# A change to a kernel

A Trainium2 kernel in raw Bass. Each change is traced through the code before it is run; then its result is given, and at the end why.

## The inputs

From the reference program:

~~~python
kernel_name = 'mk_seq_preln_d4_jaxref_r8_d32b67'
~~~

The reference program's inputs, by name, type and shape:

~~~text
L0_attn_hidden_states: float32 [2, 1024, 128]
L0_attn_w_attn: float32 [128, 384]
L0_attn_b_attn: float32 [384]
L0_attn_w_proj: float32 [128, 128]
L0_attn_b_proj: float32 [128]
L0_ffn_w_gate: int32 [384, 128]
L0_ffn_w_up: int32 [384, 128]
L0_ffn_w_down: int32 [128, 384]
L1_attn_Wq: float32 [128, 128]
L1_attn_bq: float32 [128]
L1_attn_Wk: float32 [128, 128]
L1_attn_bk: float32 [128]
L1_attn_Wv: float32 [128, 128]
L1_attn_bv: float32 [128]
L1_ffn_base_W: float32 [128, 128]
L1_ffn_base_b: float32 [128]
L1_ffn_shared_A: float32 [16, 128]
L1_ffn_shared_B: float32 [128, 16]
L1_ffn_routed_A: float32 [6, 16, 128]
L1_ffn_routed_B: float32 [6, 128, 16]
L1_ffn_router_W: float32 [6, 128]
L1_ffn_router_b: float32 [6]
L2_attn_Wq: float32 [128, 128]
L2_attn_bq: float32 [128]
L2_attn_Wk: float32 [128, 128]
L2_attn_bk: float32 [128]
L2_attn_Wv: float32 [128, 128]
L2_attn_bv: float32 [128]
L2_attn_Wo: float32 [128, 128]
L2_attn_bo: float32 [128]
L2_ffn_gate_w: float32 [128, 8]
L2_ffn_w1: float32 [8, 128, 256]
L2_ffn_b1: float32 [8, 256]
L2_ffn_w2: float32 [8, 256, 128]
L2_ffn_b2: float32 [8, 128]
L2_ffn_ln_g: float32 [8, 128]
L2_ffn_ln_b: float32 [8, 128]
L3_attn_W_qkv: float32 [128, 3072]
L3_attn_RF: float32 [16, 64, 64]
L3_attn_W_out: float32 [1024, 128]
L3_attn_b_out: float32 [128]
L3_ffn_gate_w: float32 [8, 128]
L3_ffn_w1: float32 [8, 512, 128]
L3_ffn_w2: float32 [8, 128, 512]
L3_ffn_w3: float32 [8, 512, 128]
~~~

## The kernel

This version passes the check below. Parts that the changes do not touch are left out, as marked.

~~~python
import itertools
from contextlib import ExitStack
import numpy as np
import concourse.bass as bass
from concourse import mybir
F32 = mybir.dt.float32
BF16 = mybir.dt.bfloat16
F32R = mybir.dt.float32r
I32 = mybir.dt.int32
ALU = mybir.AluOpType
ACT = mybir.ActivationFunctionType
AX = mybir.AxisListType
P = 128
B, S, D = 2, 1024, 128
T = B * S
NT = T // P
CH = 512
# ... lines 18 to 25 left out
class Norm:
    def __init__(self, nc, m, k, before, biased, counted):
        self.nc, self.m, self.k, self.before, self.biased, self.counted = nc, m, k, before, biased, counted
        self.early = before.early
        self.banks, self.bias_late = (6, 7), False
        self.split, self.splits_before = None, m.splits
# ... lines 32 to 36 left out
    def split_xnT(self):
        self.split = tuple(self.m.rounded.take(name, [P, T], F32R) for name in ("x_high", "x_low"))
        self.m.splits += 1
        return self.split
# ... lines 41 to 46 left out
    def done(self, c):
# ... lines 48 to 57 left out
    def statistics(self, dve, c):
# ... lines 59 to 62 left out
        for t in range(c * TPC, (c + 1) * TPC):
            last = nc.vector.bn_stats(m.stats[:, t, :], m.x[:, t, :])
        last.then_inc(m.ln_var, 1)
        dve.wait_ge(m.ln_var, 2 * self.value(c) - 1)
        for t in range(c * TPC, (c + 1) * TPC):
            last = nc.vector.bn_aggr(m.meanvar[:, t, :], m.stats[:, t, :])
        last.then_inc(m.ln_var, 1)
    def normalise(self, dve, c):
# ... lines 71 to 73 left out
        for t in range(c * TPC, (c + 1) * TPC):
            last = nc.vector.tensor_scalar(m.xn[:, t, :], m.x[:, t, :], m.meanvar[:, t, 0:1],
                                           m.rstd[:, t:t + 1], ALU.subtract, ALU.mult)
        last.then_inc(m.ln_xn, 1)
    def gpsimd(self, pool, bias):
# ... lines 79 to 87 left out
        for c in range(NC):
            if self.split:
                cs = slice(c * CH, (c + 1) * CH)
                high, low = self.split
                pool.wait_ge(m.x_high_set, self.split_value(c))
                nc.gpsimd.tensor_tensor(low[:, cs], m.xnT[:, cs], high[:, cs].bitcast(F32), ALU.subtract).then_inc(m.x_low_set, 1)
            if bias is not None and not self.bias_late:
                self.add_bias(pool, bias, c)
    def add_bias(self, pool, bias, c):
# ... lines 97 to 101 left out
        nc.gpsimd.tensor_tensor(xs, xs, bias.unsqueeze(1).broadcast_to([P, TPC, D]), ALU.add).then_inc(m.biased, 1)
    def wait_xnT(self, pe, c):
# ... lines 104 to 109 left out
        while self.turned < min(c + 2, NC):
# ... lines 111 to 114 left out
            for j in range(TPC):
                last = nc.tensor.transpose(m.ps[:, self.banks[n % len(self.banks)], j * P:(j + 1) * P], m.xn[:, n * TPC + j, :], m.ident[:, :])
            last.then_inc(m.ln_turned, 1)
            self.turned += 1
        pe.wait_ge(m.ln_xnT, self.value(c))
        if self.split:
            pe.wait_ge(m.x_low_set, self.split_value(c))
    def copy_xnT(self, act, c):
        nc, m = self.nc, self.m
        while self.copied < min(c + 1, NC):
            n = self.copied
            act.wait_ge(m.ln_turned, self.value(n))
            nc.scalar.activation(m.xnT[:, n * CH:(n + 1) * CH], m.ps[:, self.banks[n % len(self.banks)], :], ACT.Copy).then_inc(m.ln_xnT, 1)
            if self.split:
                act.wait_ge(m.ln_xnT, self.value(n))
                nc.scalar.activation(self.split[0][:, n * CH:(n + 1) * CH], m.xnT[:, n * CH:(n + 1) * CH], ACT.Copy).then_inc(m.x_high_set, 1)
            self.copied += 1
def l0_attn(nc, m, A, sem, sb, norm):
    H, HD, PAD, GH = 16, 8, 32, 4
    G = H // GH
    UNITS = B * G
    TB = S // P
    QC = S // CH
    SLOTS_Q, SLOTS_K = (0, 0, 0, 1, 1, 2), (0, 1, 2, 1, 0, 0)
    RUNS = [[(0, 0, 1, 3), (1, 3, 1, 2), (2, 5, 1, 1)], [(0, 0, 1, 1), (0, 4, 1, 2), (1, 1, 2, 2), (2, 2, 1, 1)]]
    STACKED = HD * len(SLOTS_Q)
    HALF = 64
    LONG = STACKED + 3
    SCALE = HD ** -0.5
    BUFS, RING, LAG = 3, 6, 3
    w = sb("l0a_w", [P, 3, D])
    wo = sb("l0a_wo", [P, D])
    bqk = sb("l0a_bqk", [P, 2])
    bv = sb("l0a_bv", [P, D])
    weight = sb("l0a_weight", [P, S])
    identb = sb("l0a_identb", [P, P], BF16)
    before = sb("l0a_before", [P, 2, P], BF16)
    parts = sb("l0a_parts", [P, 3, 2, 2 * CH], BF16)
    vones = sb("l0a_vones", [P, NT, H, HD + 1])
    qs = sb("l0a_qs", [P, BUFS, 2, S], BF16)
    ks = sb("l0a_ks", [P, BUFS, 2, S], BF16)
    negmax = sb("l0a_negmax", [P, 2, 2, GH, TB])
    nrest = sb("l0a_nrest", [P, GH, TB])
    nparts = sb("l0a_nparts", [P, 2, TB, GH * 3], BF16)
    mrows = sb("l0a_mrows", [GH * 3, 2, S], BF16)
    ring = sb("l0a_ring", [P, RING - 1, GH, CH])
# ... lines 161 to 168 stand in the diff
    v_ones, cleared, tails_in = sem("l0a_v_ones"), sem("l0a_cleared"), sem("l0a_tails_in")
    p_mm, high_set, rest_set, mid_set, low_set = (sem(f"l0a_{n}") for n in ("p_mm", "high_set", "rest_set", "mid_set", "low_set"))
    v_mm, v_set = sem("l0a_v_mm"), sem("l0a_v_set")
# ... lines 172 to 178 stand in the diff
    GROUPS = [(qc, kt) for qc in range(QC) for kt in range(TB - 1, TPC * qc - 1, -1)]
    NG = len(GROUPS)
    LAST = [max(n for n, g in enumerate(GROUPS) if g[0] == qc) for qc in range(QC)]
    PIECES = [(i, pair, j) for i in range(TB) for pair in range(2) for j in range(0, S - i * P, CH)]
    NP = len(PIECES)
    def probs(g):
        i = g % RING
        return m.xnT[:, :].rearrange("p (h n) -> p h n", h=GH) if i == 0 else ring[:, i - 1, :, :]
    def width(n):
        qc, kt = GROUPS[n]
        return min(CH, P * (kt + 1) - CH * qc)
    def piece_width(n):
        i, _, j = PIECES[n]
        return min(CH, S - i * P - j)
    HALVES = 2 * NG
    def window(u):
        return (0, HALVES - 10) if u == 1 else ((u - 1) * HALVES - 10, (u - 1) * HALVES + HALVES - 10)
    def pieces_at():
        at = {}
        for u in range(1, UNITS):
            first, end = window(u)
            span = [2 * width(h // 2 % NG) + 300 for h in range(first, end)]
            cost = [2 * piece_width(n) + 150 for n in range(NP)]
            n = spent = gone = 0
            for h, t in zip(range(first, end), span):
                gone += t
                while n < NP and (spent + cost[n] / 2) * sum(span) <= gone * sum(cost):
                    at.setdefault(h, []).append((u, n))
                    spent += cost[n]
                    n += 1
            assert n == NP
# ... lines 210 to 227 stand in the diff
    def schedule():
        yield from (("max", 0, n) for n in range(NP))
        yield from ((what, 0, 0) for what in ("split", "turn_max", "take_max"))
        due = {}
        for u in range(UNITS):
            for n in range(NG):
# ... lines 234 to 240 stand in the diff
                    for what, late in (("take_num", 1), ("turn_num", 3), ("divide", 4)):
                        due.setdefault(at + 2 * LAG + late, []).append((what, u, LAST.index(n)))
            if u:
                for what, late in (("split", 0), ("turn_max", 1), ("take_max", 2)):
                    due.setdefault(window(u)[1] + late, []).append((what, u, 0))
        for at, pieces in PIECES_AT.items():
            due[at][1:1] = [("max", u, n) for u, n in pieces]
        for at in sorted(due):
            yield from due[at]
    def sync(sp):
# ... lines 251 to 253 left out
        sp.dma_start(bv[:, :], A["L0_attn_bv"].broadcast_to([P, D])).then_inc(w_in, 16)
        sp.dma_start(weight[:, :], A["L0_attn_weight"]).then_inc(w_in, 16)
        sp.dma_start(identb[:, :], A["L0_attn_ident"]).then_inc(w_in, 16)
        sp.dma_start(before[:, :, :], A["L0_attn_before"]).then_inc(w_in, 16)
        ones = A["L0_attn_tail"][STACKED:LONG, :].unsqueeze(1).broadcast_to([LONG - STACKED, 2, S])
        for buf in range(BUFS):
            for e in range(2):
                sp.dma_start(ks[HALF * e + STACKED:HALF * e + LONG, buf, :, :], ones).then_inc(tails_in, 16)
        for c in range(NC):
            for j in range(2):
                sp.wait_ge(low_set, 2 * c + j + 1)
                for part, slot, step, n in RUNS[j]:
                    dst = scratch[j, slot:slot + step * (n - 1) + 1:step, :, c * CH:(c + 1) * CH].rearrange("s f t -> f s t")
                    src = parts[:, part, j, c % 2 * CH:(c % 2 + 1) * CH].unsqueeze(1).broadcast_to([P, n, CH])
                    sp.dma_start(dst, src).then_inc(parts_out[c // QC], 16)
            if c == QC - 1:
                for u in range(BUFS):
# ... lines 271 to 276 left out
    def maxima(sp, u):
        sp.wait_ge(mrows_set, u + 1)
        for h in range(GH):
            rows = qs[HALF * (h % 2) + STACKED:HALF * (h % 2) + LONG, u % BUFS, h // 2, :]
            sp.dma_start(rows, mrows[3 * h:3 * h + 3, u % 2, :]).then_inc(mrows_in[u % BUFS], 16)
    def stack(sp, u):
        b, g = divmod(u, G)
        sp.wait_ge(parts_out[b], OUT)
        if u >= BUFS:
            sp.wait_ge(s_mm, 2 * HALVES * (u - BUFS + 1))
        for j, to in enumerate((qs, ks)):
            src = scratch[j].rearrange("s (r h) t -> (s r) h t", h=H)
            for e in range(2):
                first = g * GH + e
# ... lines 291 to 313 stand in the diff
            norm.wait_xnT(pe, c)
            for j in range(2):
                n = 2 * c + j
                if n >= 4:
                    pe.wait_ge(rest_set, n - 3)
                nc.tensor.matmul(m.ps[:, n % 4, :], w[:, j, :], m.xnT[:, c * CH:(c + 1) * CH], start=True, stop=True).then_inc(p_mm, 1)
            if c:
                pe.wait_ge(v_set, c)
            for t in range(c * TPC, (c + 1) * TPC):
                mm = nc.tensor.matmul(m.ps[:, 4, t % TPC * P:(t % TPC + 1) * P], m.xnT[:, t * P:(t + 1) * P], w[:, 2, :], start=True, stop=True)
# ... lines 324 to 326 left out
        pe.wait_ge(tails_in, 16 * 2 * BUFS)
        def scores_by_query(u, n):
            i, pair, j = PIECES[n]
            k = u * NP + n
            if n == 0:
                pe.wait_ge(stack_in[u % BUFS], STACK * (u // BUFS + 1))
# ... lines 333 to 335 left out
            wd = piece_width(n)
            for e in range(2):
                rows = slice(HALF * e, HALF * e + STACKED)
                mm = nc.tensor.matmul(m.ps[:, bank + e, 0:wd], qs[rows, u % BUFS, pair, i * P:(i + 1) * P],
                                      ks[rows, u % BUFS, pair, i * P + j:i * P + j + wd], start=True, stop=(j > 0), skip_group_check=True)
            if j == 0:
                for e in range(2):
                    mm = nc.tensor.matmul(m.ps[:, bank + e, 0:P], identb[:, :], before[:, 0, :], start=False, stop=True, skip_group_check=True)
            mm.then_inc(a_mm, 1)
        in_bank7 = {"num": 0, "max": 0}
        def turn_maxima(u, _):
# ... lines 347 to 349 left out
            in_bank7["max"] += 1
            for i in range(TB):
                mm = nc.tensor.transpose(m.ps7b[0:GH * 3, i * P:(i + 1) * P], nparts[:, u % 2, i, :], identb[:, :])
            mm.then_inc(n_turned, 1)
        def scores_by_key(u, at):
            n, p = at
            qc, kt = GROUPS[n]
            h = u * HALVES + 2 * n + p
            if n == 0 and p == 0:
# ... lines 359 to 380 stand in the diff
                else:
                    pe.wait_ge(cleared, 1)
            for h in range(GH):
                mm = nc.tensor.matmul(m.ps[PAD * h:PAD * h + HD + 1, 6, 0:wd], vones[:, b * TB + kt, u % G * GH + h, :],
                                      probs(u * NG + n)[:, h, 0:wd], start=(kt == TB - 1), stop=(n == LAST[qc]), skip_group_check=True)
            mm.then_inc(pv_mm, 1)
        def turn_numerators(u, qc):
            k = u * QC + qc
            pe.wait_ge(num_out, k + 1)
# ... lines 390 to 393 left out
            for j in range(TPC):
                mm = nc.tensor.transpose(m.ps[:, 7, j * P:(j + 1) * P], numT[:, k % 2, j * P:(j + 1) * P], m.ident[:, :])
            mm.then_inc(num_turned, 1)
        do = {"max": scores_by_query, "turn_max": turn_maxima, "exp": scores_by_key, "times_v": times_v, "turn_num": turn_numerators}
        for what, u, n in schedule():
            if what in do:
                do[what](u, n)
        pe.wait_ge(max_set, NP * UNITS)
        for c in range(NC):
            pe.wait_ge(o_set, min(UNITS * QC, (c // QC + 1) * G * QC))
            for j in range(TPC):
                mm = nc.tensor.transpose(m.ps[:, c, j * P:(j + 1) * P], o[:, c * TPC + j, :], m.ident[:, :])
# ... lines 406 to 411 left out
    def scalar(act):
        def high(n):
# ... lines 414 to 418 left out
            nc.scalar.activation(parts[:, 0, n % 2, cs], m.ps[:, n % 4, :], ACT.Identity, bias=bqk[:, n % 2:n % 2 + 1]).then_inc(high_set, 1)
        def mid(n):
            cs = slice(n // 2 % 2 * CH, (n // 2 % 2 + 1) * CH)
            act.wait_ge(rest_set, n + 1)
            nc.scalar.activation(parts[:, 1, n % 2, cs], rest[:, n % 2, :], ACT.Copy).then_inc(mid_set, 1)
        high(0)
        for n in range(2 * NC):
            if n + 1 < 2 * NC and n + 1 != 2 * QC:
                high(n + 1)
# ... lines 428 to 433 stand in the diff
            wd = width(n)
            if g >= RING:
                act.wait_ge(pv_mm, g - RING + 1)
            for e in range(2):
                act.wait_ge(s_mm, 2 * (2 * g + p) + e + 1)
                nc.scalar.activation(probs(g)[:, 2 * p + e, 0:wd], m.ps[:, 4 + e, 0:wd], ACT.Exp, scale=SCALE).then_inc(exps, 1)
        def take_numerators(u, qc):
            k = u * QC + qc
            act.wait_ge(pv_mm, u * NG + LAST[qc] + 1)
            if k >= 2:
                act.wait_ge(num_turned, k - 1)
            nc.scalar.activation(numT[:, k % 2, :], m.ps[:, 6, :], ACT.Copy).then_inc(num_out, 1)
        def take_maxima(u, _):
            act.wait_ge(n_turned, u + 1)
            nc.scalar.activation(mrows[:, u % 2, :], m.ps7b[0:GH * 3, :], ACT.Copy).then_inc(mrows_set, 1)
        do = {"exp": exp, "take_num": take_numerators, "take_max": take_maxima}
        for what, u, n in schedule():
            if what in do:
                do[what](u, n)
        for c in range(NC):
# ... lines 454 to 456 left out
            nc.scalar.activation(oT, m.ps[:, c, :], ACT.Copy).then_inc(oT_set, 1)
    def vector(dve, after):
        def left_of_high(n):
# ... lines 460 to 464 left out
            nc.vector.scalar_tensor_tensor(out=rest[:, n % 2, :], in0=m.ps[:, n % 4, :], scalar=bqk[:, n % 2:n % 2 + 1],
                                           in1=parts[:, 0, n % 2, cs], op0=ALU.add, op1=ALU.subtract).then_inc(rest_set, 1)
        left_of_high(0)
        for n in range(2 * NC):
# ... lines 469 to 472 left out
            if n % 2:
                dve.wait_ge(v_mm, c + 1)
                dve.wait_ge(v_ones, 1)
                nc.vector.tensor_tensor(vones[:, c * TPC:(c + 1) * TPC, :, 0:HD], m.ps[:, 4, :].rearrange("p (t h e) -> p t h e", h=H, e=HD),
                                        bv[:, :].rearrange("p (h e) -> p h e", e=HD).unsqueeze(1).broadcast_to([P, TPC, H, HD]), ALU.add).then_inc(v_set, 1)
            dve.wait_ge(mid_set, n + 1)
            nc.vector.tensor_tensor(parts[:, 2, n % 2, cs], rest[:, n % 2, :], parts[:, 1, n % 2, cs], ALU.subtract).then_inc(low_set, 1)
# ... lines 480 to 483 left out
        def maximum(u, n):
# ... lines 485 to 488 left out
            nc.vector.tensor_reduce(negmax[:, u % 2, j // CH, 2 * pair:2 * pair + 2, i], m.ps[:, bank:bank + 2, 0:piece_width(n)], AX.X, ALU.max,
                                    negate=True).then_inc(max_set, 1)
        def split_maxima(u, _):
# ... lines 492 to 501 left out
            nc.vector.tensor_tensor(nrest[:, :, :], mine, part(0), ALU.subtract).then_inc(nsplit, 1)
            dve.wait_ge(nsplit, 4 * u + 3)
            nc.vector.tensor_copy(part(1), nrest[:, :, :]).then_inc(nsplit, 1)
            dve.wait_ge(nsplit, 4 * u + 4)
            nc.vector.tensor_tensor(part(2), nrest[:, :, :], part(1), ALU.subtract).then_inc(nparts_set, 1)
        def divide(u, qc):
            k = u * QC + qc
            b, g = divmod(u, G)
            dve.wait_ge(num_turned, k + 1)
            turned = m.ps[:, 7, :].rearrange("p (t h e) -> p t h e", h=GH, e=PAD)
            r = rec[:, k % 2, :].rearrange("p (t h) -> p t h", h=GH)
            nc.vector.reciprocal(r, turned[:, :, :, HD]).then_inc(rec_set, 1)
            dve.wait_ge(rec_set, k + 1)
# ... lines 515 to 525 stand in the diff
        for c in range(NC):
            dve.wait_ge(y_mm, c + 1)
            dve.wait_ge(m.biased, norm.biased_value(c))
            xs = m.x[:, c * TPC:(c + 1) * TPC, :]
            nc.vector.tensor_tensor(xs, m.ps[:, c, :].rearrange("p (j d) -> p j d", d=D), xs, ALU.add).then_inc(x_done, 1)
            after(dve, c)
    return Part([(x_done, norm.done(c)) for c in range(NC)], tensor=tensor, vector=vector, scalar=scalar, gpsimd=gpsimd, sync=sync,
                before_norm={"gpsimd": set_ones}, bias="L0_attn_b_proj")
def l0_ffn(nc, m, A, sem, sb, norm):
    F = 384
    FT = F // P
    SCALE = 1.0 / 127.0
# ... lines 538 to 548 left out
    def dequantise(dve):
        dve.wait_ge(w_in, w_all)
        nc.vector.tensor_scalar(w[:, :, :], wi[:, :, :], SCALE, None, ALU.mult).then_inc(w_scaled, 1)
    def tensor(pe):
# ... lines 553 to 561 left out
        def down(c):
            if c >= 2:
                pe.wait_ge(x_done, norm.done(c - 2))
            for f in range(FT):
                pe.wait_ge(h_done, c * FT + f + 1)
                for j in range(TPC):
                    mm = nc.tensor.matmul(m.ps[:, 4 + c % 2, j * P:(j + 1) * P], hT[:, c % 2, f, j * P:(j + 1) * P],
                                          w[:, 2, f * P:(f + 1) * P], start=(f == 0 and j == 0), stop=(f == FT - 1), skip_group_check=True)
# ... lines 570 to 596 left out
    return Part([(x_done, norm.done(c)) for c in range(NC)], tensor=tensor, vector=vector, scalar=scalar, sync=sync,
                before_norm={"vector": dequantise})
def l1_attn(nc, m, A, sem, sb, norm):
    H, HD = 16, 8
    HB = NT // 2
    SCALE = HD ** -0.5
# ... lines 603 to 618 left out
    step, exps, x_done = sem("l1a_step"), sem("l1a_exps"), sem("l1a_x_done")
    ORDER = [t for half in range(2) for pos in range(2) for t in range(pos * HB + half * TPC, pos * HB + half * TPC + TPC)]
    def sync(sp):
# ... lines 622 to 626 left out
        sp.dma_start(bias[:, 0, :], A["L1_attn_bkv"][0:1, :].broadcast_to([P, D])).then_inc(w_in, 16)
        sp.dma_start(bias[:, 1, :], A["L1_attn_bkv"][1:2, :].broadcast_to([P, D])).then_inc(w_in, 16)
        sp.dma_start(bias[:, 4, :], A["L1_attn_bkv"][1:2, :].broadcast_to([P, D])).then_inc(w_in, 16)
    def widen(dve):
        dve.wait_ge(w_in, w_all)
        for j in range(2):
            ins = nc.vector.tensor_copy(bwide[:, j, :], bcol[:, j:j + 1].broadcast_to([P, P]))
# ... lines 634 to 641 left out
    def take_rotated(act):
        act.wait_ge(rot_mm, 1)
        nc.scalar.activation(w[:, 2:4, :].rearrange("p a b -> p (a b)"), m.ps[:, 0, 0:2 * P], ACT.Copy)
        nc.scalar.activation(bias[:, 2:4, :].rearrange("p a b -> p (a b)"), m.ps[:, 0, 2 * P:4 * P], ACT.Copy).then_inc(rot_set, 1)
    def tensor(pe):
        pe.wait_ge(rot_set, 1)
        for n, t in enumerate(ORDER):
# ... lines 649 to 652 left out
            width = 2 * D if t < HB else 3 * D
            nc.tensor.matmul(m.ps[:, n % 4, 0:width], m.xnT[:, t * P:(t + 1) * P], cols, start=True, stop=True).then_inc(mm_done, 1)
    def scalar(act):
        norm.copy_xnT(act, NC - 1)
        for half in range(2):
            act.wait_ge(step, STEPS * half + 4)
            nc.scalar.activation(ex[:, :, :], sc[:, :, :], ACT.Exp, scale=SCALE).then_inc(exps, 1)
    STEPS = 11
    def vector(dve, after):
# ... lines 662 to 671 left out
        for half in range(2):
# ... lines 673 to 683 left out
            then(nc.vector.tensor_tensor(sc[:, :, :], sc[:, :, :], mx[:, :].unsqueeze(1).broadcast_to([P, 2, TPC * H]), ALU.subtract))
# ... lines 685 to 688 left out
            dve.wait_ge(exps, half + 1)
# ... lines 690 to 692 left out
            weight = lambda j: ex[:, j, :].rearrange("p (t h) -> p t h", h=H).unsqueeze(3).broadcast_to([P, TPC, H, HD])
            split = lambda a: a.rearrange("p t (h e) -> p t h e", e=HD)
# ... lines 695 to 704 left out
def l1_ffn(nc, m, A, sem, sb, norm):
# ... lines 706 to 720 left out
    h_mm, step, exps = sem("l1f_h_mm"), sem("l1f_step"), sem("l1f_exps")
    h_set, turned, hT_set = sem("l1f_h_set"), sem("l1f_turned"), sem("l1f_hT_set")
    y_mm, x_done = sem("l1f_y_mm"), m.x_done
    def sync(sp):
        for dst, name in ((wa, "L1_ffn_wa"), (wb, "L1_ffn_wb"), (base, "L1_ffn_base")):
            sp.dma_start(dst[:, :], A[name]).then_inc(w_in, 16)
        sp.dma_start(rb[:, :], A["L1_ffn_rb"].broadcast_to([P, E])).then_inc(w_in, 16)
    def tensor(pe):
# ... lines 729 to 736 left out
        for c in range(NC + 1):
# ... lines 738 to 744 left out
            if c:
                b = c - 1
                pe.wait_ge(hT_set, b + 1)
                if b >= 2:
                    pe.wait_ge(x_done, norm.done(b - 2))
# ... lines 750 to 755 left out
    def scalar(act):
        norm.copy_xnT(act, NC - 1)
        act.wait_ge(step, STEP_D)
        nc.scalar.activation(e_[:, :, :], e_[:, :, :], ACT.Exp).then_inc(exps, 1)
        for c in range(NC):
# ... lines 761 to 763 left out
            nc.scalar.activation(hT[:, c % 2, :], m.ps[0:HID, 4 + c % 2, :], ACT.Copy).then_inc(hT_set, 1)
    STEP_D = 3 + RANK_STEPS
    def vector(dve, after):
# ... lines 767 to 787 left out
        dve.wait_ge(exps, 1)
# ... lines 789 to 811 left out
def l2_attn(nc, m, A, sem, sb, norm):
    H, HD = 16, 8
    G = H // 4
    PAD = 32
# ... lines 816 to 825 left out
    low, expd = (early[:, n * 2 * CH:(n + 1) * 2 * CH].rearrange("p (a b) -> p a b", a=2) for n in range(2))
# ... lines 827 to 831 left out
    at = sb("l2a_at", [P, 2, G, 4 * P])
# ... lines 833 to 842 left out
    qm_set, a_mm, a_set, s_mm, s_set = (sem(f"l2a_{n}") for n in ("qm_set", "a_mm", "a_set", "s_mm", "s_set"))
# ... lines 844 to 846 left out
    def sync(sp):
# ... lines 848 to 850 left out
        sp.dma_start(bv[:, :], A["L2_attn_bv"].broadcast_to([P, D])).then_inc(w_in, 16)
# ... lines 852 to 859 left out
    def gpsimd(pool):
        pool.wait_ge(own_set, 1)
        for t in range(NT):
# ... lines 863 to 866 left out
            nc.gpsimd.tensor_tensor(qm[:, t % 2, :, :], phi[:, 0, t * P:(t + 1) * P].unsqueeze(1).broadcast_to([P, 4, P]),
                                    own[:, :].unsqueeze(2).broadcast_to([P, 4, P]), ALU.mult).then_inc(qm_set, 1)
            if 1 <= t <= NC:
                norm.add_bias(pool, m.bias_of["L2_attn_bo"], t - 1)
    def tensor(pe):
# ... lines 872 to 895 left out
        def scores(t):
            pe.wait_ge(qm_set, t + 1)
            for g in range(G):
                if t:
                    pe.wait_ge(a_set, G * (t - 1) + g + 1)
                rows = slice(PAD * g, PAD * (g + 1))
                nc.tensor.matmul(m.ps[:, g, :], phi[rows, 1, t * P:(t + 1) * P], qm[rows, t % 2, :, :], start=True, stop=True).then_inc(a_mm, 1)
        def add_state(t):
            if t:
                pe.wait_ge(s_set, t)
            nc.tensor.matmul(m.ps[:, 7, 0:H * VW], ktok[:, t, :], vpad[:, t, :, 0:VW], start=(t % TB == 0), stop=True,
                             skip_group_check=True).then_inc(s_mm, 1)
        def numerators(t):
# ... lines 909 to 915 left out
            for g in range(G):
                pe.wait_ge(a_set, G * t + g + 1)
                for j in range(4):
                    mm = nc.tensor.matmul(m.ps[PAD * j:PAD * (j + 1), 4, g * P:(g + 1) * P], vpad[:, t, 4 * g + j, :],
                                          at[:, t % 2, g, j * P:(j + 1) * P], start=(t % TB == 0 and g == 0), stop=(g == G - 1),
                                          skip_group_check=True)
# ... lines 922 to 929 left out
        def project(c):
            pe.wait_ge(o_set, (c + 1) * TPC)
            if c:
                pe.wait_ge(x_done, norm.done(c - 1))
# ... lines 934 to 952 left out
    def scalar(act):
# ... lines 954 to 960 left out
        for c in range(NC):
            act.wait_ge(k_turned, c + 1)
            nc.scalar.activation(ktok[:, c * TPC:(c + 1) * TPC, :].rearrange("p t d -> p (t d)"), m.ps[:, 5, :], ACT.Copy).then_inc(ktok_set, 1)
        def oT_copy(c):
            act.wait_ge(o_turned, c + 1)
            nc.scalar.activation(oT[:, :], m.ps[:, 6, :], ACT.Copy).then_inc(oT_set, 1)
        for t in range(NT):
# ... lines 968 to 970 left out
            nc.scalar.activation(numT[:, t % 2, :], m.ps[:, 4, :], ACT.Copy).then_inc(n_out, 1)
# ... lines 972 to 974 left out
    def vector(dve, after):
        def lower(n):
# ... lines 977 to 979 left out
            nc.vector.tensor_scalar(low[:, n % 2, :], m.ps[:, n % 4, :], bqk[:, n % 2:n % 2 + 1], 0.0, ALU.add, ALU.min).then_inc(lowered, 1)
# ... lines 981 to 983 left out
        for n in range(2 * NC):
            if n + 1 < 2 * NC:
                lower(n + 1)
            if n % 2:
# ... lines 988 to 991 left out
                nc.vector.tensor_tensor(vpad[:, ts, :, 0:HD], m.ps[:, 4, :].rearrange("p (t h e) -> p t h e", h=H, e=HD),
                                        bv[:, :].rearrange("p (h e) -> p h e", e=HD).unsqueeze(1).broadcast_to([P, TPC, H, HD]), ALU.add).then_inc(v_set, 1)
# ... lines 994 to 1000 left out
        def mask_scores(t):
            if t >= 2:
                dve.wait_ge(n_mm, t - 1)
            for g in range(G):
                dve.wait_ge(a_mm, G * t + g + 1)
                nc.vector.tensor_tensor(at[:, t % 2, g, :].rearrange("p (j q) -> p j q", q=P), m.ps[:, g, :].rearrange("p (j q) -> p j q", q=P),
                                        causal[:, :].unsqueeze(1).broadcast_to([P, 4, P]), ALU.mult).then_inc(a_set, 1)
        def mask_state(t):
            dve.wait_ge(s_mm, t + 1)
            nc.vector.tensor_tensor(state[:, (t + 1) % 2, :, 0:VW], m.ps[:, 7, 0:H * VW].rearrange("p (h e) -> p h e", e=VW),
                                    hmask[:, :].unsqueeze(2).broadcast_to([P, H, VW]), ALU.mult).then_inc(s_set, 1)
        def divide(t):
# ... lines 1013 to 1018 left out
            nc.vector.tensor_tensor(o[:, t, :].rearrange("p (h e) -> p h e", e=HD), turned[:, :, 0:HD],
                                    rec[:, t % 2, :].unsqueeze(2).broadcast_to([P, H, HD]), ALU.mult).then_inc(o_set, 1)
# ... lines 1021 to 1038 left out
def l2_ffn(nc, m, A, sem, sb, norm):
# ... lines 1040 to 1060 left out
    logits, step, exps = sem("l2f_logits"), sem("l2f_step"), sem("l2f_exps")
# ... lines 1062 to 1067 left out
    def sync(sp):
        sp.dma_start(gate[:, :], A["L2_ffn_gate_w"]).then_inc(small_in, 16)
        sp.dma_start(lnb[:, :], A["L2_ffn_ln_b"]).then_inc(small_in, 16)
        sp.dma_start(b2[:, :, :].rearrange("p e d -> p (e d)"), A["L2_ffn_b2"].broadcast_to([P, E * D])).then_inc(small_in, 16)
        sp.dma_start(lng[:, :, :].rearrange("p e d -> p (e d)"), A["L2_ffn_ln_g"].broadcast_to([P, E * D])).then_inc(small_in, 16)
# ... lines 1073 to 1137 left out
    def scalar(act):
        norm.copy_xnT(act, NC - 1)
        act.wait_ge(step, 2 + RANK_STEPS)
        nc.scalar.activation(gap[:, :], gap[:, :], ACT.Exp).then_inc(exps, 1)
        def turn(c):
            act.wait_ge(turned, c + 1)
            nc.scalar.activation(wteT[:, c * CH:(c + 1) * CH], m.ps[0:E, 6 + c % 2, :], ACT.Copy).then_inc(wteT_set, 1)
# ... lines 1145 to 1165 left out
    def gpsimd(pool):
# ... lines 1167 to 1169 left out
        def add_b2(i, k):
            c = k % NC
            nc.gpsimd.tensor_tensor(xb[:, k % 4, :, :], m.xn[:, c * TPC:(c + 1) * TPC, :],
                                    b2[:, expert(i, k), :].broadcast_to([P, TPC, D]), ALU.add).then_inc(xb_done, 1)
# ... lines 1174 to 1176 left out
        def body(i, k, n, last=False):
# ... lines 1178 to 1193 left out
        last = E // 2 - 1
        for k in range(UNROLL):
            body(last, k, None, last=(k >= UNROLL - 2))
        for k in (UNROLL - 2, UNROLL - 1):
            pool.wait_ge(zn_done, last * UNROLL + (k + 1))
            times_g(last, k)
    def vector(dve, after):
# ... lines 1201 to 1212 left out
        dve.wait_ge(exps, 1)
# ... lines 1214 to 1239 left out
        def shift(i, k, last=False):
# ... lines 1241 to 1280 left out
def l3_attn(nc, m, A, sem, sb, norm):
# ... lines 1282 to 1285 left out
    sb("rounded", [P, ROUNDED])
# ... lines 1287 to 1293 left out
    rows = sb("l3a_rows", [P, 2])
# ... lines 1295 to 1306 left out
    recip, high, rest = (phik[:, n // 2, n % 2 * CH:(n % 2 + 1) * CH] for n in range(3))
# ... lines 1308 to 1313 left out
    s_mm = sem("l3a_s_mm")
# ... lines 1315 to 1324 left out
    N_REC = 7
# ... lines 1326 to 1329 left out
    def sync(sp):
# ... lines 1331 to 1334 left out
        sp.dma_start(rows[:, :], A["L3_attn_rows"]).then_inc(w_in, 16)
# ... lines 1336 to 1342 left out
    def tensor(pe):
# ... lines 1344 to 1357 left out
        def phi_k_xn(n):
# ... lines 1359 to 1365 left out
            if t == TB - 1:
                mm.then_inc(s_mm, 1)
# ... lines 1368 to 1396 left out
        def normaliser(c):
# ... lines 1398 to 1402 left out
            for r in range(RT):
                g = 32 * (r % 4)
                mm = nc.tensor.matmul(m.ps[g:g + 32, 2, :], knorm[:, b, r, :], phiq[:, c % 2, r, :], start=(r < 4), stop=(r >= 4),
                                      skip_group_check=True)
# ... lines 1407 to 1420 left out
        def finish(c):
            pe.wait_ge(n_rec, N_REC * (c + 1))
            pe.wait_ge(tail_act, 2 * (c // (NC // B)) + 2)
            if c:
                pe.wait_ge(x_done, norm.done(c - 1))
# ... lines 1426 to 1448 left out
    def scalar(act):
        for n in range(4):
            act.wait_ge(prod, n + 1)
            nc.scalar.activation(wrf_high[:, 4 * n:4 * n + 4, :].rearrange("p a b -> p (a b)"), m.ps[:, n, :], ACT.Copy).then_inc(prod_high, 1)
    def low_products(dve):
        dve.wait_ge(w_in, w_all)
        nc.vector.tensor_copy(sel[:, :, :], sel_in).then_inc(sel_set, 1)
        for n in range(4):
            dve.wait_ge(prod_high, n + 1)
            flat = lambda a: a[:, 4 * n:4 * n + 4, :].rearrange("p a b -> p (a b)")
            nc.vector.tensor_tensor(flat(wrf_low), m.ps[:, n, :], flat(wrf_high).bitcast(F32), ALU.subtract).then_inc(prod_low, 1)
    def scalar_main(act):
        def s_copy(b):
            act.wait_ge(s_mm, b + 1)
# ... lines 1463 to 1479 left out
        def tail_copy(b, dst, n):
            act.wait_ge(tail_mm, n)
            nc.scalar.activation(dst.rearrange("p (a b) c -> p a (b c)", a=2), m.ps[:, 6:8, :], ACT.Copy).then_inc(tail_act, 1)
# ... lines 1483 to 1494 left out
    def vector(dve, after):
        def knorms(b):
            dve.wait_ge(s_out, b + 1)
            nc.vector.tensor_tensor(knorm[:, b, :, :], kmask[:, :, :], s_sb[:, b, :, D:SW].broadcast_to([P, RT, 32]), ALU.mult).then_inc(knorm_set, 1)
        def mask_kv(b):
            dve.wait_ge(tail_mm, 3 * b + 2)
            nc.vector.tensor_tensor(kv[:, :, :], m.ps[:, 6:8, :].rearrange("p a (b c) -> p (a b) c", c=P),
                                    blocks[:, :].unsqueeze(1).broadcast_to([P, RT, P]), ALU.mult).then_inc(tail_dve, 1)
        def reciprocals(c, step):
            done = N_REC * c
# ... lines 1505 to 1512 left out
            elif step == 5:
                dve.wait_ge(n_rec, done + 4)
                nc.vector.tensor_copy(high.bitcast(F32R), recip).then_inc(n_rec, 1)
                nc.vector.tensor_scalar(rest, recip, rows[:, 1:2], None, ALU.mult).then_inc(n_rec, 1)
            elif step == 6:
                if c >= 2:
                    dve.wait_ge(b_mm, (c - 1) * RT)
                dve.wait_ge(n_rec, done + 6)
                nc.vector.scalar_tensor_tensor(out=rn[:, c % 2, :], in0=high, scalar=rows[:, 0:1], in1=rest, op0=ALU.mult, op1=ALU.add).then_inc(n_rec, 1)
# ... lines 1522 to 1545 left out
def l3_ffn(nc, m, w_dram, gate_dram, sem, sb, sb_late, norm):
# ... lines 1547 to 1566 left out
    PIECES = 4
    SPLIT_AT = {(1, 2): 0, (2, 0): 1, (2, 2): 2, (3, 0): 3}
    exps = sem("l3f_exps")
# ... lines 1570 to 1584 left out
    def tensor(pe):
        pe.wait_ge(gate_in, gate_all)
        for t in range(NT):
            if t % TPC == 0:
                norm.wait_xnT(pe, t // TPC)
            last = nc.tensor.matmul(m.ps[:, 5, t * E:(t + 1) * E], m.xnT[:, t * P:(t + 1) * P], gate[:, :], start=True, stop=True)
        last.then_inc(logits, 1)
# ... lines 1592 to 1607 left out
        def down(i, k):
            u, c = divmod(k, NC)
            pe.wait_ge(y_done, i * (2 * NC) + (k + 1))
            for f in range(FT):
                pe.wait_ge(h_done, i * (2 * NC * FT) + (k * FT + f + 1 + 2))
                for j in range(TPC):
                    last = nc.tensor.matmul(m.ps[:, 4 + k % 2, j * P:(j + 1) * P], hT[:, k % 2, f, j * P:(j + 1) * P],
                                            w[:, u, W2 + f * P:W2 + (f + 1) * P], start=(f == 0 and j == 0),
                                            stop=(f == FT - 1), skip_group_check=True)
            last.then_inc(down_done, 1)
# ... lines 1618 to 1626 left out
    def scalar(act):
        def split_w(u, q):
            nc.scalar.activation(w_high[:, u, columns(q)], w[:, u, columns(q)], ACT.Copy).then_inc(w_high_set, 1)
# ... lines 1630 to 1635 left out
        def routing_exps():
            act.wait_ge(shifted, 1)
            nc.scalar.activation(e1[:, :, :], d1[:, :, :], ACT.Exp, scale=-1.0).then_inc(exps, 1)
            act.wait_ge(shifted, 2)
            nc.scalar.activation(e2[:, :, :], d2[:, :, :], ACT.Exp, scale=-1.0).then_inc(exps, 1)
        def body(i, last, first=False):
# ... lines 1642 to 1656 left out
    def vector(dve, after):
        dve.sem_inc(h_done, 2)
        dve.sem_inc(y_done, 2)
        def low(out, whole, high, done):
            return nc.vector.tensor_tensor(out, whole, high.bitcast(F32), ALU.subtract).then_inc(done, 1)
# ... lines 1662 to 1673 left out
        def distances():
            nc.vector.tensor_tensor(d1[:, :, :], bc(r.first[:, :]), L[:, :, :], ALU.subtract).then_inc(shifted, 1)
# ... lines 1676 to 1684 left out
        def weights():
            dve.wait_ge(exps, 2)
# ... lines 1687 to 1706 left out
        def outputs(i, k):
# ... lines 1708 to 1710 left out
            for j in range(TPC):
                t = c * TPC + j
                last = nc.vector.scalar_tensor_tensor(out=m.x[:, t, :], in0=m.ps[:, 4 + k % 2, j * P:(j + 1) * P],
                                                      scalar=wte[:, t, bass.ds(i * 2 + u, 1)], in1=m.x[:, t, :],
                                                      op0=ALU.mult, op1=ALU.add)
            last.then_inc(y_done, 1)
        def body(i, last, first=False):
# ... lines 1718 to 1770 left out
class Arena:
    def __init__(self, area):
        self.area, self.used = area, 0
    def fresh(self):
        self.used = 0
        return self.take
    def take(self, name, shape, dt=F32):
        size = {F32: 4, F32R: 4, I32: 4, BF16: 2}[dt]
        words = (int(np.prod(shape[1:])) * size + 31) // 32 * 8
        assert self.used + words <= self.area.shape[1], (name, self.used, words)
        flat = self.area[0:shape[0], self.used:self.used + words]
        self.used += words
        flat = (flat if dt in (F32, F32R) else flat.bitcast(dt))[:, 0:int(np.prod(shape[1:]))]
        if len(shape) == 2:
            return flat
        names = "abcd"[:len(shape) - 1]
        return flat.rearrange(f"p ({' '.join(names)}) -> p {' '.join(names)}", **{n: k for n, k in zip(names[1:], shape[2:])})
def program(nc, A, out, parts):
    with ExitStack() as ctx:
        def sb(name, shape, dt=F32):
            return ctx.enter_context(nc.sbuf_tensor(name, shape, dt))
        def sem(name):
            return ctx.enter_context(nc.semaphore(name))
        m = Memory()
        m.ps = ctx.enter_context(nc.psum_tensor("ps", [P, 8, 512], F32))
# ... lines 1796 to 1801 left out
        m.ident = sb("ident", [P, P])
# ... lines 1803 to 1817 left out
        with nc.sbuf_tensor("arena0", [P, ARENAS[0]], F32) as area0:
            arenas[0] = Arena(area0)
        m.rounded = Arena(sb("rounded", [P, ROUNDED], F32R))
# ... lines 1821 to 1845 left out
        last = built[-1][1]
# ... lines 1847 to 1851 left out
        def _(sp):
# ... lines 1853 to 1855 left out
            sp.dma_start(m.ident[:, :], A["ident"]).then_inc(m.consts_in, 16)
            sp.dma_start(m.descending[:, :], A["descending"]).then_inc(m.consts_in, 16)
            for n, name in enumerate(BIASES):
                m_bias = m.bias[:, n, :]
                sp.dma_start(m_bias, A[name].broadcast_to([P, D])).then_inc(m.consts_in, 16)
# ... lines 1861 to 1867 left out
            for c in range(NC):
                sp.wait_ge(*last.ready[c])
# ... lines 1870 to 1872 left out
        def _(pe):
# ... lines 1874 to 1879 left out
        def _(dve):
# ... lines 1881 to 1886 left out
        def _(act):
# ... lines 1888 to 1892 left out
        def _(pool):
# ... lines 1894 to 1902 left out
def layouts(a):
# ... lines 1904 to 1923 left out
    before = np.where(np.tril(np.ones((P, P)), -1) > 0, -1e30, 0)
# ... lines 1925 to 1972 left out
    rows = np.zeros((4, 32, 2), np.float32)
# ... lines 1974 to 1991 left out
~~~

## The check

Each version is built for the chip and then run in the instruction-level simulator with its race detector on. The run must end, and the outputs must be finite and agree with the reference within bounds. A version can fail by a data race, a semaphore race, a deadlock, NaN or inf, wrong values, a read of memory that it has not written, or a refusal by the build. The simulator fills memory that was never written with NaN and refuses most reads of bytes that still belong to an earlier tile.

## Change 1, to the kernel above

~~~diff
--- before.py
+++ after.py
@@ -161,8 +161,13 @@
     numT = sb("l0a_numT", [P, 2, CH])
     rest = numT
     rec = sb("l0a_rec", [P, 2, TPC * GH])
+    logw = ring[:, 0, :, :].rearrange("p h n -> p (h n)")[:, 0:S]
     o = m.xn
     oT = numT[:, 0, :]
+    sb("rounded", [P, 2 * S + P])
+    m.rounded.fresh()
+    log_high, log_low = (m.rounded.take(f"l0a_log_{n}", [P, S], F32R) for n in ("high", "low"))
+    identr = m.rounded.take("l0a_identr", [P, P], F32R)
     scratch = A["scratch"]
     parts_out = [sem(f"l0a_parts_out{b}") for b in range(B)]
     w_in, w_all = norm.loads(7)
@@ -172,7 +177,8 @@
     stack_in = [sem(f"l0a_stack_in{n}") for n in range(BUFS)]
     mrows_in = [sem(f"l0a_mrows_in{n}") for n in range(BUFS)]
     a_mm, max_set, nsplit, nparts_set, n_turned, mrows_set = (sem(f"l0a_{n}") for n in ("a_mm", "max_set", "nsplit", "nparts_set", "n_turned", "mrows_set"))
-    s_mm, exps, weighed_v, weighed_p = (sem(f"l0a_{n}") for n in ("s_mm", "exps", "weighed_v", "weighed_p"))
+    s_mm, exps, weighed = (sem(f"l0a_{n}") for n in ("s_mm", "exps", "weighed"))
+    log_steps = sem("l0a_log_steps")
     pv_mm, num_out, num_turned, rec_set, o_set = (sem(f"l0a_{n}") for n in ("pv_mm", "num_out", "num_turned", "rec_set", "o_set"))
     o_turned, oT_set, y_mm = (sem(f"l0a_{n}") for n in ("o_turned", "oT_set", "y_mm"))
     x_done = m.x_done
@@ -210,18 +216,13 @@
         return at
     PIECES_AT = pieces_at()
     def shares():
-        by_pool, pool, dve = set(), 0.0, 0.0
+        by_pool, pool, gone = set(), 0.0, 0.0
         for h in range(UNITS * HALVES):
-            dve += sum(150 + 1.04 * 2 * piece_width(n) for _, n in PIECES_AT.get(h, ()))
-            u, n = divmod(h // 2, NG)
-            if h % HALVES == 0:
-                dve += 4000
-            k = 2 * width(n)
-            if pool + 100 + 2.45 * k <= dve + 160 + 1.2 * k:
+            k = 2 * width(h // 2 % NG)
+            gone += 1.8 * k
+            if pool <= gone:
                 by_pool.add(h)
                 pool += 100 + 2.45 * k
-            else:
-                dve += 160 + 1.2 * k
         return by_pool
     BY_POOL = shares()
     POOL_COUNT = list(itertools.accumulate(h in BY_POOL for h in range(UNITS * HALVES)))
@@ -234,7 +235,6 @@
                 for p in range(2):
                     at = 2 * (u * NG + n) + p
                     due.setdefault(at, []).insert(0, ("exp", u, (n, p)))
-                    due.setdefault(at + 2, []).append(("weigh", u, (n, p)))
                 at = 2 * (u * NG + n)
                 due.setdefault(at + 2 * LAG + 1, []).append(("times_v", u, n))
                 if n in LAST:
@@ -291,23 +291,31 @@
                 sp.dma_start(to[HALF * e:HALF * e + STACKED, u % BUFS, :, :],
                              src[:, first:first + 3:2, b * S:(b + 1) * S]).then_inc(stack_in[u % BUFS], 16)
     STACK, OUT = 16 * 4, 16 * QC * (len(RUNS[0]) + len(RUNS[1]))
-    def weigh(eng, engine, u, n, p, done):
+    def weight_at(n):
         qc, kt = GROUPS[n]
+        return CH * qc - P * kt + S - P
+    def weigh(pool, u, n, p):
         h = u * HALVES + 2 * n + p
         k = width(n)
         e = probs(u * NG + n)[:, 2 * p:2 * p + 2, 0:k]
-        at = CH * qc - P * kt + S - P
-        eng.wait_ge(exps, 2 * h + 2)
-        engine.tensor_tensor(e, e, weight[:, at:at + k].unsqueeze(1).broadcast_to([P, 2, k]), ALU.mult).then_inc(done, 1)
+        at = weight_at(n)
+        pool.wait_ge(exps, 2 * h + 2)
+        nc.gpsimd.tensor_tensor(e, e, weight[:, at:at + k].unsqueeze(1).broadcast_to([P, 2, k]), ALU.mult).then_inc(weighed, 1)
     def set_ones(pool):
         nc.gpsimd.memset(vones[:, :, :, HD:HD + 1], 1.0).then_inc(v_ones, 1)
     def gpsimd(pool):
         pool.wait_ge(w_in, w_all)
+        pool.wait_ge(log_steps, 1)
+        nc.gpsimd.tensor_scalar(logw, weight[:, :], 1e-30, None, ALU.max).then_inc(log_steps, 1)
+        pool.wait_ge(log_steps, 3)
+        nc.gpsimd.tensor_scalar(logw, logw, 1 / SCALE, None, ALU.mult).then_inc(log_steps, 1)
+        pool.wait_ge(log_steps, 5)
+        nc.gpsimd.tensor_tensor(log_low, logw, log_high.bitcast(F32), ALU.subtract).then_inc(log_steps, 1)
         for u in range(UNITS):
             for n in range(NG):
                 for p in range(2):
                     if u * HALVES + 2 * n + p in BY_POOL:
-                        weigh(pool, nc.gpsimd, u, n, p, weighed_p)
+                        weigh(pool, u, n, p)
     def tensor(pe):
         pe.wait_ge(w_in, w_all)
         for c in range(NC):
@@ -359,22 +367,34 @@
                 pe.wait_ge(mrows_in[u % BUFS], 16 * GH * (u // BUFS + 1))
             wd = width(n)
             diagonal = kt // TPC == qc
+            with_log = h not in BY_POOL
             for e in range(2):
                 rows = slice(HALF * e, HALF * e + LONG)
                 if h:
                     pe.wait_ge(exps, 2 * h - 1 + e)
                 mm = nc.tensor.matmul(m.ps[:, 4 + e, 0:wd], ks[rows, u % BUFS, p, kt * P:(kt + 1) * P],
-                                      qs[rows, u % BUFS, p, CH * qc:CH * qc + wd], start=True, stop=not diagonal, skip_group_check=True)
+                                      qs[rows, u % BUFS, p, CH * qc:CH * qc + wd], start=True, stop=not (diagonal or with_log), skip_group_check=True)
+                if not (diagonal or with_log):
+                    mm.then_inc(s_mm, 1)
+            if with_log:
+                pe.wait_ge(log_steps, 6)
+            for e in range(2):
+                if with_log:
+                    at = weight_at(n)
+                    nc.tensor.matmul(m.ps[:, 4 + e, 0:wd], identr, log_high[:, at:at + wd], start=False, stop=False, skip_group_check=True)
+                    mm = nc.tensor.matmul(m.ps[:, 4 + e, 0:wd], identr, log_low[:, at:at + wd], start=False, stop=not diagonal, skip_group_check=True)
                 if diagonal:
                     mm = nc.tensor.matmul(m.ps[:, 4 + e, wd - P:wd], identb[:, :], before[:, 1, :], start=False, stop=True, skip_group_check=True)
-                mm.then_inc(s_mm, 1)
+                if diagonal or with_log:
+                    mm.then_inc(s_mm, 1)
         def times_v(u, n):
             b = u // G
             qc, kt = GROUPS[n]
             wd = width(n)
-            done = POOL_COUNT[u * HALVES + 2 * n + 1]
-            pe.wait_ge(weighed_p, done)
-            pe.wait_ge(weighed_v, u * HALVES + 2 * n + 2 - done)
+            last = u * HALVES + 2 * n + 1
+            pe.wait_ge(weighed, POOL_COUNT[last])
+            if last not in BY_POOL or last - 1 not in BY_POOL:
+                pe.wait_ge(exps, 2 * (last if last not in BY_POOL else last - 1) + 2)
             if kt == TB - 1:
                 if u * QC + qc:
                     pe.wait_ge(num_out, u * QC + qc)
@@ -428,6 +448,12 @@
             mid(n)
             if n + 1 == 2 * QC:
                 high(n + 1)
+        nc.scalar.activation(identr, m.ident[:, :], ACT.Copy).then_inc(log_steps, 1)
+        act.wait_ge(log_steps, 2)
+        nc.scalar.activation(logw, logw, ACT.Ln).then_inc(log_steps, 1)
+        act.wait_ge(log_steps, 4)
+        nc.scalar.activation(log_high, logw, ACT.Copy).then_inc(log_steps, 1)
+        act.wait_ge(log_steps, 6)
         def exp(u, at):
             n, p = at
             g = u * NG + n
@@ -515,11 +541,7 @@
             t0 = b * TB + qc * TPC
             nc.vector.tensor_tensor(o[:, t0:t0 + TPC, g * GH * HD:(g + 1) * GH * HD].rearrange("p t (h e) -> p t h e", e=HD),
                                     turned[:, :, :, 0:HD], r.unsqueeze(3).broadcast_to([P, TPC, GH, HD]), ALU.mult).then_inc(o_set, 1)
-        def weigh_mine(u, at):
-            n, p = at
-            if u * HALVES + 2 * n + p not in BY_POOL:
-                weigh(dve, nc.vector, u, n, p, weighed_v)
-        do = {"max": maximum, "split": split_maxima, "weigh": weigh_mine, "divide": divide}
+        do = {"max": maximum, "split": split_maxima, "divide": divide}
         for what, u, n in schedule():
             if what in do:
                 do[what](u, n)
~~~

### Trace

1. Diff by hunk.
 - Hunk 1: `logw` is a view of the first 1024 floats of `ring[:, 0]`. `sb("rounded", [P, 2 * S + P])` is reserved after all the other tiles. `m.rounded.fresh()` is followed by takes of `log_high`, `log_low` and `identr`.
 - Hunk 2: `weighed_v` and `weighed_p` become `weighed`; `log_steps` is new.
 - Hunk 3: `shares` changes which halves go to GpSimd.
 - Hunk 4: the "weigh" items leave the schedule.
 - Hunk 5: `weigh` is for GpSimd only; three preparation instructions are added there.
 - Hunk 6: PE adds two F32R matmuls per bank (4, 5) and changes the `s_mm` increments and the `times_v` waits.
 - Hunk 7: ScalarE gains three activations.
 - Hunk 8: the DVE weighing goes.

2. Does the `log_steps` chain close? ScalarE `identr` makes 1. Pool waits 1, max makes 2. ScalarE waits 2, Ln makes 3. Pool waits 3, mult makes 4. ScalarE waits 4, `log_high` makes 5. Pool waits 5, `log_low` makes 6. ScalarE and PE wait for 6. Each increment follows a wait for the one before, so each value has one maker and no cycle arises here. `pool.wait_ge(w_in, w_all)` covers the first read of `weight`.

3. Is `logw` safe in the ring? `probs(g)` with g % 6 == 1 is `ring[:, 0]`. Its first writer is `exp` at g = 1, on ScalarE after `act.wait_ge(log_steps, 6)`. The last read of `logw` is the instruction that makes 6. That wait closes it.

4. `s_mm` by hand. A half that is neither diagonal nor with log increments once per bank in the first loop. Any other half increments once per bank in the second, after its last matmul. That is two per half, in bank order, so `2 * (2 * g + p) + e + 1` still holds. The score matmul has `start=True` over 128 partitions and the additions have `start=False`, so they accumulate as the Trainium skill's PSUM page describes. Widths are 128 to 512, one bank.

5. `times_v`, with the DVE waits gone. If half `last` is not Pool's, PE waits `exps` to 2*last+2, which covers both halves. If only `last - 1` is not Pool's, it waits for 2*(last-1)+2. Pool's halves come through `weighed >= POOL_COUNT[last]`, and Pool itself waited on `exps`. At halves 0 and 1: `pool <= gone` is 0 <= 1.8k, so half 0 is Pool's; all cases are covered. Reuse of a slot waits on `pv_mm`. For the removed DVE items, `due[at]` still starts with "exp", so the insertion at `[1:1]` finds its list.

6. Values. exp(SCALE * (s + ln(w)/SCALE)) equals w * exp(SCALE * s) for positive w; the clamp at 1e-30 gives a tiny factor. Whether any weight is negative is in left-out layout lines. The inputs are fp32 in SBUF on GpSimd and F32R pairs on PE, with no PSUM operand on GpSimd. `low` of `split_xnT` already uses the same F32R subtraction form.

7. Which bytes are `log_high`, `log_low` and `identr`? `fresh()` sets `used = 0`, so they lie at offsets 0..4095, 4096..8191 and 8192..8703 of the `rounded` tensor. In `program`, `with nc.sbuf_tensor("arena0", ...) as area0:` ends before `sb("rounded", [P, ROUNDED], F32R)` is allocated. So the space of `arena0` is released first and `rounded` takes the place at its start. The line `sb("rounded", [P, ROUNDED])` in `l3_attn` fits this: it stands near that function's head and reserves those bytes in the arena so that nothing else sits on them.

8. Does the new reservation do the same? `take` hands out bytes from `self.used` upwards. In `l0_attn` the call stands after `l0a_rec`, so it reserves bytes past all the other tiles, not offset 0. Offsets from the start: w 0..1535, wo ..2047, bqk ..2079, bv ..2591, weight 2592..6687, identb ..6943, before ..7455, then parts 7456..19743. The three takes, 8704 bytes, therefore cover w, wo, bqk, bv, weight, identb, before and the first 1248 bytes of parts. The arena choice per part is in left-out lines. Should `l0_attn` use another arena, the takes would fall in an arena that this reservation does not protect, and its tenant is then not visible.

9. Is the overlap ordered with the users? `identr` is at 8192..8703, which in `parts` is bytes 736..1247: part 0, j 0, columns 368..623 in BF16. Columns 512..623 belong to odd c. The last DMA of them is at c = 3, j = 0, after `sp.wait_ge(low_set, 7)`, signalled on `parts_out`. ScalarE issues `identr` after `mid(7)`, whose wait is `rest_set >= 8`; no wait on `parts_out` stands between. That DMA read and the ScalarE write are unordered.

10. More of the same. `log_high` covers bv, which DVE reads for c = 3 after `v_mm`; the `log_steps` chain has no printed wait on `v_set`. `log_low` covers `identb` and `before`, which PE reads in `scores_by_query` from the first pieces, with no `log_steps` wait there. `weight`, still read by Pool's `weigh`, is overwritten, and so is `wo` before the projection. So both would be lost to their readers too, after the races.

11. Space: the `l0_attn` tiles sum to 103840 bytes, and the reservation makes 112544. `ARENAS[0]` is left out, so the assertion in `take` cannot be judged. `ROUNDED` is also unseen, but `split_xnT` takes 4096 words from it, against 2176 here.

12. Weighing. The semaphore chains, PSUM banks and ring reuse hold. The fault is the placement: the takes begin at offset 0 of memory shared with the arena, while the reservation is at its end. The first meeting is the ScalarE write of `identr` against the outgoing DMA of `parts`, and soon after `log_low` against the PE reads of `identb`. The overwritten `weight` and `wo` come behind that, and a refusal over arena size is a smaller possibility. The forecast is a data race, subject to the unseen lines that assign arenas.

Verdict before the run: it fails with a data race (chance of passing: 24 in 100).

### Result

The version failed with a data race.

~~~text
RaceCondition: Single-core race (core 0)
WRITE(rounded) without proper synchronization with prior op READ(arena0) that updates None to 16, but this WRITE only waited on None >= 0. The prior op is SDMA packets on HWDGE queue of SP (qSPDynamicHW) engines 0,1,2,3,4,5,6,7,8,9,10,11,12,13,14,15 (#49 on engine 0).
Prior Instruction I-109 :  SP DMACopy wait:S[l0a_low_set]>=5 out=[dt.bfloat16@scratch_set+1024:[[2048, 128], [262144, 3], [1, 512]]] in=[dt.bfloat16@arena0_set+3728:[[65800, 128], [0, 3], [1, 512]]] queue=qSPDynamicHW mode=Copy oob_is_err=True cce_op=AluOpType.bypass single_packet=False ant_dge_precooked=True  update:S[l0a_parts_out1]+=16
Current Instruction I-9574 : ACT Activation out=[dt.float32r@rounded_set+2048:[[10240, 128], [1, 128]]] in=[dt.float32@ident_set:[[128, 128], [1, 128]], 0, 1, 0] func=ActivationFunctionType.Copy  update:S[l0a_log_steps]++1
~~~

## Trying a fix

Steps 8 and 9 found this: `identr` at `rounded_set+2048` meets the DMA read of `parts` at `arena0_set+3728`; `low_set>=5` makes it c = 2, not c = 3. A repair can reserve offset 0, which cures step 10's overlaps too; extra waits alone would still destroy `weight`.

~~~diff
--- before.py
+++ after.py
@@ -143,4 +143,5 @@
     SCALE = HD ** -0.5
     BUFS, RING, LAG = 3, 6, 3
+    sb("rounded", [P, 2 * S + P])
     w = sb("l0a_w", [P, 3, D])
     wo = sb("l0a_wo", [P, D])
@@ -165,5 +166,4 @@
     o = m.xn
     oT = numT[:, 0, :]
-    sb("rounded", [P, 2 * S + P])
     m.rounded.fresh()
     log_high, log_low = (m.rounded.take(f"l0a_log_{n}", [P, S], F32R) for n in ("high", "low"))
~~~

The reservation of 2176 words now covers exactly the three takes, so every tile of `l0_attn` starts at byte 8704 or later. The total stays at 112544 bytes, and the message's row of 65800 BF16 elements gives 131600, so space holds. What remains is what the first race hid: the sign of the weights, the precision of the F32R pairs, and a wait in left-out lines that leaned on the removed DVE weighing. The `log_steps`, `s_mm` and `exps` counts hold, so passing is likely. Chance of passing: 80 in 100.

The patched version passed the check.

The run confirms that the reservation at the head clears the reported race and that nothing hidden behind it fails the check; the patched version was not run on a chip. The patch cures the fault: it adds no wait, gives up no overlap and keeps the whole change. Its two hunks are one move, tested together. The forecast's worries, the sign of the weights and a wait in left-out lines, did not show in this run.

## Why change 1 failed

The rule, from the code: `m.rounded` is allocated after `with nc.sbuf_tensor("arena0", ...)` has ended, so a part in that arena that takes from `m.rounded` must keep tiles that are still in use off those bytes. The patch does this by reserving them before the other tiles. Before the change, no printed line of `l0_attn` took from it.

A chip would be harmed. The Trainium skill's DMA page makes the full semaphore count the proof of completion. Timing aside, `log_high` overwrites part of `weight`, which Pool still reads.

The trace in hindsight. The verdict was right. Steps 7 to 9 decided it: the shared base, the offsets, and the missing wait before `identr`. Recounting gives the same offsets and totals.

Step 9 followed the pair at c = 3; the checker met c = 2, in columns 368 to 511 of the same overlap.

Step 8's doubt about which arena is settled by the message. Step 11's doubt about space closes too: the build accepted the failing version, and the patched version needs the same total. Step 10 leaned in part on left-out lines of `scores_by_query` and the projection; the patched version removes those overlaps as well.

To carry over. When a change takes tiles from a second allocator laid over the same memory, compute the byte range it hands out and check that the reservation in the other allocator covers that range, not just the same size at another offset, or that the uses of each tile it overlaps are ordered all before the new writes or, its own writes included, all after the last use of the new tiles.
